# Filler matmuls that keep the TensorE clock up through the short path, and an earlier `low(0)` in the expert phase

A Trainium2 kernel in raw Bass, reviewed for correctness before it was run.

## The reference

~~~python
import numpy as np
import jax
import jax.numpy as jnp
def _softmax(x, axis=-1):
    return jax.nn.softmax(x, axis=axis)
def _gelu(x):
    return jax.nn.gelu(x, approximate=True)
def _silu(x):
    return jax.nn.silu(x)
def _sigmoid(x):
    return jax.nn.sigmoid(x)
def _layernorm(x, axis=-1, eps=1e-05):
    m = jnp.mean(x, axis=axis, keepdims=True)
    v = jnp.var(x, axis=axis, keepdims=True)
    return (x - m) / jnp.sqrt(v + eps)
def _scatter_add(tgt, idx, src, axis=0):
    return tgt.at[idx].add(src)
def _segment_sum(src, seg, n):
    return jax.ops.segment_sum(src, seg, n)
kernel_name = 'mk_xattn_ffn_d1_seqx_r2_94b504'
def setup_inputs(seed: int=0):
    np.random.seed(seed)
    _w = jnp.asarray
    def _rec_inputs():
        import jax
        import jax.numpy as jnp
        _rk = jax.random.key(seed)
        x = -0.0002928 + 1 * jax.random.normal(jax.random.fold_in(_rk, 1), (32, 256, 512), jnp.float32)
        _lenS = 256 - jax.random.randint(jax.random.fold_in(_rk, 7), (32,), 0, max(1, 256 // 4) + 1, jnp.int32)
        _lenS2 = 256 - jax.random.randint(jax.random.fold_in(_rk, 8), (32,), 0, max(1, 256 // 4) + 1, jnp.int32)
        _ctx_1024P = jax.random.normal(jax.random.fold_in(_rk, 11), (32, 16, 512), jnp.float32)
        _ctx_1024c = jax.random.dirichlet(jax.random.fold_in(_rk, 511), 0.3 * jnp.ones((16,), jnp.float32), (32, 256))
        _ctx_1024t = jnp.einsum('bsk,bkd->bsd', _ctx_1024c, _ctx_1024P)
        _ctx_1024t = _ctx_1024t * jax.lax.rsqrt(jnp.mean(jnp.square(_ctx_1024t)) + 1e-12) * 0.953939
        ctx_1024 = -1.39393e-06 + 0.999914 * (_ctx_1024t + 0.3 * jax.random.normal(jax.random.fold_in(_rk, 611), (32, 256, 512), jnp.float32))
        _validS = jnp.arange(256)[None, :] < _lenS[:, None]
        _validS2 = jnp.arange(256)[None, :] < _lenS2[:, None]
        _causal = jnp.tril(jnp.ones((256, 256), dtype=bool))
        mask_BxS2_bf1 = jnp.ones((32, 256), dtype=bool)
        mask_BxSxS2_bk0 = jnp.logical_not(jnp.broadcast_to(_validS2[:, None, :], (32, 256, 256)))
        return (x, ctx_1024, mask_BxS2_bf1, mask_BxSxS2_bk0)
    x, ctx_1024, mask_BxS2_bf1, mask_BxSxS2_bk0 = _rec_inputs()
    def _L0_xattn_setup():
        import math
        import jax, jax.numpy as jnp
        import numpy as np
        NUM_HEADS = 16
        EMBED_DIM = 512
        HEAD_DIM = EMBED_DIM // NUM_HEADS
        N, S = (2, 1024)
        def _mha(Q, K, V, Wq, Wk, Wv, Wo, padding_mask, attention_mask):
            n, s, e = Q.shape
            q = (Q @ Wq.T).reshape(n, s, NUM_HEADS, HEAD_DIM).transpose(0, 2, 1, 3)
            k = (K @ Wk.T).reshape(n, s, NUM_HEADS, HEAD_DIM).transpose(0, 2, 1, 3)
            v = (V @ Wv.T).reshape(n, s, NUM_HEADS, HEAD_DIM).transpose(0, 2, 1, 3)
            scores = jnp.einsum('nhqd,nhkd->nhqk', q, k) / math.sqrt(HEAD_DIM)
            neg_inf = jnp.float32(-jnp.inf)
            pm = padding_mask[:, None, :, None]
            scores = jnp.where(pm, scores, neg_inf)
            scores = jnp.where(attention_mask[:, None, :, :], scores, neg_inf)
            attn = jax.nn.softmax(scores, axis=-1)
            attn = jnp.where(jnp.isnan(attn), 0.0, attn)
            out = jnp.einsum('nhqk,nhkd->nhqd', attn, v)
            out = out.transpose(0, 2, 1, 3).reshape(n, s, e)
            out = out @ Wo.T
            return out
        key = jax.random.key(seed)
        ks = jax.random.split(key, 7)
        scale = 1.0 / math.sqrt(EMBED_DIM)
        Q = jax.random.normal(ks[0], (N, S, EMBED_DIM), dtype=jnp.float32)
        K = jax.random.normal(ks[1], (N, S, EMBED_DIM), dtype=jnp.float32)
        V = jax.random.normal(ks[2], (N, S, EMBED_DIM), dtype=jnp.float32)
        Wq = jax.random.normal(ks[3], (EMBED_DIM, EMBED_DIM), dtype=jnp.float32) * scale
        Wk = jax.random.normal(ks[4], (EMBED_DIM, EMBED_DIM), dtype=jnp.float32) * scale
        Wv = jax.random.normal(ks[5], (EMBED_DIM, EMBED_DIM), dtype=jnp.float32) * scale
        Wo = jax.random.normal(ks[6], (EMBED_DIM, EMBED_DIM), dtype=jnp.float32) * scale
        padding_mask = jnp.ones((N, S), dtype=bool)
        attention_mask = jnp.broadcast_to(jnp.tril(jnp.ones((S, S), dtype=bool)), (N, S, S))
        return {'Q': Q, 'K': K, 'V': V, 'Wq': Wq, 'Wk': Wk, 'Wv': Wv, 'Wo': Wo, 'padding_mask': padding_mask, 'attention_mask': attention_mask}
    _L0_xattn_all = _L0_xattn_setup()
    _L0_xattn_in = {k: v for k, v in _L0_xattn_all.items() if k in ('Wq', 'Wk', 'Wv', 'Wo')}
    del _L0_xattn_all
    def _L0_ffn_setup():
        import math
        import jax, jax.numpy as jnp
        import numpy as np
        D_CONTENT = 512
        D_POSITION = 32
        NUM_TILES = 8
        BATCH = 8
        SEQ = 1024
        def make_pe(seq_len, d_pos):
            pos = jnp.arange(seq_len, dtype=jnp.float32)[:, None]
            div = jnp.exp(jnp.arange(0, d_pos, 2, dtype=jnp.float32) * (-math.log(10000.0) / d_pos))
            ang = pos * div
            pe = jnp.zeros((seq_len, d_pos), dtype=jnp.float32)
            pe = pe.at[:, 0::2].set(jnp.sin(ang))
            pe = pe.at[:, 1::2].set(jnp.cos(ang))
            return pe
        key = jax.random.key(seed)
        k1, k2, k3, k4 = jax.random.split(key, 4)
        x = jax.random.normal(k1, (BATCH, SEQ, D_CONTENT), dtype=jnp.float32)
        tile_sigs = jax.random.normal(k2, (NUM_TILES, D_POSITION), dtype=jnp.float32)
        lim = 1.0 / math.sqrt(D_CONTENT)
        W = jax.random.uniform(k3, (NUM_TILES, D_CONTENT, D_CONTENT), minval=-lim, maxval=lim, dtype=jnp.float32)
        b = jax.random.uniform(k4, (NUM_TILES, D_CONTENT), minval=-lim, maxval=lim, dtype=jnp.float32)
        return {'x': x, 'tile_sigs': tile_sigs, 'W': W, 'b': b}
    _L0_ffn_all = _L0_ffn_setup()
    _L0_ffn_in = {k: v for k, v in _L0_ffn_all.items() if k in ('tile_sigs', 'W', 'b')}
    del _L0_ffn_all
    return {'x': x, 'ctx_1024': ctx_1024, 'mask_BxS2_bf1': mask_BxS2_bf1, 'mask_BxSxS2_bk0': mask_BxSxS2_bk0, 'L0_xattn_Wq': _L0_xattn_in['Wq'], 'L0_xattn_Wk': _L0_xattn_in['Wk'], 'L0_xattn_Wv': _L0_xattn_in['Wv'], 'L0_xattn_Wo': _L0_xattn_in['Wo'], 'L0_ffn_tile_sigs': _L0_ffn_in['tile_sigs'], 'L0_ffn_W': _L0_ffn_in['W'], 'L0_ffn_b': _L0_ffn_in['b']}
def reference(x, ctx_1024, mask_BxS2_bf1, mask_BxSxS2_bk0, L0_xattn_Wq, L0_xattn_Wk, L0_xattn_Wv, L0_xattn_Wo, L0_ffn_tile_sigs, L0_ffn_W, L0_ffn_b):
    import jax
    import jax.numpy as jnp
    def _L0_xattn_ref(Q, K, V, Wq, Wk, Wv, Wo, padding_mask, attention_mask):
        import math
        import jax, jax.numpy as jnp
        import numpy as np
        NUM_HEADS = 16
        EMBED_DIM = 512
        HEAD_DIM = EMBED_DIM // NUM_HEADS
        N, S = (2, 1024)
        def _mha(Q, K, V, Wq, Wk, Wv, Wo, padding_mask, attention_mask):
            n, s, e = Q.shape
            q = (Q @ Wq.T).reshape(n, s, NUM_HEADS, HEAD_DIM).transpose(0, 2, 1, 3)
            k = (K @ Wk.T).reshape(n, s, NUM_HEADS, HEAD_DIM).transpose(0, 2, 1, 3)
            v = (V @ Wv.T).reshape(n, s, NUM_HEADS, HEAD_DIM).transpose(0, 2, 1, 3)
            scores = jnp.einsum('nhqd,nhkd->nhqk', q, k) / math.sqrt(HEAD_DIM)
            neg_inf = jnp.float32(-jnp.inf)
            pm = padding_mask[:, None, :, None]
            scores = jnp.where(pm, scores, neg_inf)
            scores = jnp.where(attention_mask[:, None, :, :], scores, neg_inf)
            attn = jax.nn.softmax(scores, axis=-1)
            attn = jnp.where(jnp.isnan(attn), 0.0, attn)
            out = jnp.einsum('nhqk,nhkd->nhqd', attn, v)
            out = out.transpose(0, 2, 1, 3).reshape(n, s, e)
            out = out @ Wo.T
            return out
        return _mha(Q, K, V, Wq, Wk, Wv, Wo, padding_mask, attention_mask)
    def _L0_ffn_ref(x, tile_sigs, W, b):
        import math
        import jax, jax.numpy as jnp
        import numpy as np
        D_CONTENT = 512
        D_POSITION = 32
        NUM_TILES = 8
        BATCH = 8
        SEQ = 1024
        def make_pe(seq_len, d_pos):
            pos = jnp.arange(seq_len, dtype=jnp.float32)[:, None]
            div = jnp.exp(jnp.arange(0, d_pos, 2, dtype=jnp.float32) * (-math.log(10000.0) / d_pos))
            ang = pos * div
            pe = jnp.zeros((seq_len, d_pos), dtype=jnp.float32)
            pe = pe.at[:, 0::2].set(jnp.sin(ang))
            pe = pe.at[:, 1::2].set(jnp.cos(ang))
            return pe
        B, S, D = x.shape
        P = tile_sigs.shape[1]
        pe = make_pe(S, P)
        scores = jnp.einsum('sp,tp->st', pe, jnp.sign(tile_sigs))
        idx = jnp.argmax(scores, axis=-1)
        y_all = jnp.einsum('bsd,tod->bsto', x, W) + b
        idx4 = jnp.broadcast_to(idx[None, :, None, None], (B, S, 1, D))
        out = jnp.take_along_axis(y_all, idx4, axis=2)[:, :, 0]
        return out
    x = x + _L0_xattn_ref(_layernorm(x, axis=-1), ctx_1024, ctx_1024, L0_xattn_Wq, L0_xattn_Wk, L0_xattn_Wv, L0_xattn_Wo, mask_BxS2_bf1, mask_BxSxS2_bk0)
    x = x + _L0_ffn_ref(_layernorm(x, axis=-1), L0_ffn_tile_sigs, L0_ffn_W, L0_ffn_b)
    return x
_drawn_inputs = setup_inputs
def setup_inputs(seed=0):
    import zlib
    import numpy as np
    out = dict(_drawn_inputs(seed))
    spreads = {}
    factors = {'L0_ffn_b': 2.862}
    for name, (base, spread) in spreads.items():
        noise = np.random.default_rng([zlib.crc32(name.encode()), seed]).standard_normal(out[name].shape)
        drawn = base * np.exp(spread * noise) if base else spread * noise
        out[name] = jnp.asarray(drawn.astype(out[name].dtype))
    for name, factor in factors.items():
        out[name] = (out[name] * factor).astype(out[name].dtype)
    return out
~~~

## The kernel before

This version passed the check below.

Parts that the change does not touch are left out, as marked.

~~~python
from contextlib import ExitStack
import numpy as np
import concourse.bass as bass
from concourse import mybir
F32 = mybir.dt.float32
F32R = mybir.dt.float32r
I32 = mybir.dt.int32
U32 = mybir.dt.uint32
U8 = mybir.dt.uint8
U16 = mybir.dt.uint16
BF16 = mybir.dt.bfloat16
ALU = mybir.AluOpType
ACT = mybir.ActivationFunctionType
AX = mybir.AxisListType
P = 128
B, S, DM = 32, 256, 512
H, DH = 16, 32
KC = DM // P
HG = P // DH
BK = 64
NBLKS = S // BK
SCALE = float(DH) ** -0.5
EPS = 1e-5
BIG = 3e38
FLOOR = -1e38
TINY = 1e-30
NE, DP = 8, 32
PB = P // B
NR = (S + NE * (PB - 1)) // PB
OOB = 1 << 20
CHOOSE = (P, NE, NE, NE * NE, 1, 2)
SLOTS = (PB * NR, NR)
# ... lines 33 to 43 left out
class Drains:
    def __init__(self, names, bank_of, signals):
        self.names, self.bank_of, self.signals = names, bank_of, signals
    def count(self, names, bank):
        return self.signals * sum(bank in self.bank_of(n) for n in names)
    def before(self, i, name, bank):
        return i * self.count(self.names, bank) + self.count(self.names[:self.names.index(name)], bank)
    def after(self, i, name, bank):
        return self.before(i, name, bank) + self.signals
# ... lines 53 to 58 left out
A_BANK = {"K": 0, "KT": 1, "Q0": 0, "Q1": 1, "Q2": 0, "Q3": 1, "V": 0, "PV0": 0, "PV1": 1, "PV2": 1, "PV3": 0,
# ... lines 60 to 99 left out
def kernel_program(nc, x, x_t, ctx_t, mask, pad, wq, wk, wv, wo, sigs_t, wf, bf, ident_d, choose_d, slots_d, place_d, pe_t, out):
    y_rows = nc.dram_tensor("y_scratch", (B * S, DM), F32, kind="Internal").ap()
    x_quarters = nc.dram_tensor("x_scratch", (KC * B, S, P), F32, kind="Internal").ap()
    top = ExitStack()
    with top:
        def sb(name, shape, dt=F32, stack=top):
            return stack.enter_context(nc.sbuf_tensor(name, shape, dt))
        def sem(name):
            return top.enter_context(nc.semaphore(name))
        pS = top.enter_context(nc.psum_tensor("pS", [P, 2, 2 * 512], F32))
        pT = top.enter_context(nc.psum_tensor("pT", [P, 2, 512], F32))
        pA = top.enter_context(nc.psum_tensor("pA", [P, 2, 512], F32))
# ... lines 112 to 116 left out
        short_flag = sb("short_flag", [1, 1], I32)
        ones = sb("ones", [P, P])
        expert_at = sb("expert_at", [P, 2], I32)
        position_of = sb("position_of", [1, NR, PB], I32)
# ... lines 121 to 130 left out
        attn_stack = ExitStack()
        w_hi = {n: sb(f"w{n}_hi", [P, KC, DM], F32R, attn_stack) for n in "qkv"}
        w_lo = {n: sb(f"w{n}_lo", [P, KC, DM], F32R, attn_stack) for n in "qkv"}
        w_hi["o"] = sb("wo_hi", [P, KC, DM], F32R, attn_stack)
        w_lo["o"] = sb("wo_lo", [P, KC, DM], F32R, attn_stack)
        FULL = f = Form(1, NBLKS)
# ... lines 137 to 164 left out
        SHORT = h = Short()
# ... lines 166 to 223 left out
        FIRST_FREE, LATER_FREE, LAST_FREE = (0, 1, 2, 4, 5), (6, 7), (3,)
        wf_loaded = [sem(f"wf_loaded_{t}") for t in range(NE)]
        wf_hi_ready = sem("wf_hi_ready")
        HIGH_ORDER = (0, 1, 2, 4, 5, 6, 7, 3)
# ... lines 228 to 247 left out
        ident_rounded = sem("ident_rounded")
        ones_set = sem("ones_set")
        half_set = sem("half_set")
        wk_loaded = [sem(f"wk_loaded_{c}") for c in range(KC)]
# ... lines 252 to 267 left out
        FOUND = 3 + 5
        MATCHED = FOUND + 10
# ... lines 270 to 359 left out
        def store_rows(sp, rows, batch, half, ring):
            sp.dma_start(y_rows[rows, :], y_biased[:, ring, :]).then_inc(y_stored[ring], 16)
            dst = x_quarters.rearrange("(i b) s f -> b s i f", i=KC)
            sp.dma_start(dst[batch, half * P:(half + 1) * P] if isinstance(batch, int) else
                         dst[batch, half * P:(half + 1) * P].rearrange("a s i f -> (a s) i f"),
                         y_normal[:, ring, :].rearrange("p (i f) -> p i f", i=KC)).then_inc(y_stored[ring], 16)
        def full_sync(sp, f):
            c = f.c
            def load_x(g, q):
                row = sp.snap(g * (c * P) + q * P) if not isinstance(g, int) else g * c * P + q * P
                if not (isinstance(g, int) and g == 0):
                    b, count = f.output_read(g - 1, q)
                    wait(sp, all_a_drained[b], count)
                sp.dma_start(f.x_sb[:, q, :], x[bass.ds(row, P), :]).then_inc(all_x_loaded[q], 16)
            def first_batch(g):
# ... lines 375 to 467 left out
        def full_scalar(act, f):
# ... lines 469 to 473 left out
            def xt_high(g, q):
                act.wait_ge(all_xt_done, g * c + q + 1)
                act.copy(f.xt_hi[:, :, q * P:(q + 1) * P], pT[:, q % 2, :].rearrange("p (c n) -> p c n", c=KC))\
                    .then_inc(all_xt_hi_ready, 1)
            def k_copy(g, t):
# ... lines 479 to 508 left out
            def pt_copy(i, q):
                for n in range(f.nbk):
                    act.wait_ge(pt_done, (i * c + q) * f.nbk + n + 1)
                    for b in range(2):
                        act.copy(f.pt[:, n, 4 * b:4 * b + 4, :].rearrange("p r n -> p (r n)"), pT[:, b, :])\
                            .then_inc(all_t_drained[b], 2)
            def normalise(g, q):
# ... lines 516 to 520 left out
            def ot_high(i, q):
                act.wait_ge(all_ot_done, i * c + q + 1)
                wait(act, op_done, i * c + q)
                act.copy(f.ot_hi[:].rearrange("p c n -> p (c n)"), pT[:, q % 2, :]).then_inc(ot_hi_ready, 1)
            def group(i):
                ctx_high(i)
# ... lines 527 to 545 left out
        def full_vector(dve, f):
# ... lines 547 to 556 left out
            def xt_low(g, q):
                dve.wait_ge(all_xt_hi_ready, g * c + q + 1)
                t = slice(q * P, (q + 1) * P)
                dve.tensor_tensor(f.xt_lo[:, :, t], pT[:, q % 2, :].rearrange("p (c n) -> p c n", c=KC),
                                  f.xt_hi[:, :, t].bitcast(F32), ALU.subtract).then_inc(all_t_drained[q % 2], 2)
            def mask_scores(i, q):
# ... lines 563 to 565 left out
                for k in range(f.nbk):
# ... lines 567 to 569 left out
                    dve.tensor_tensor(f.s_sb[:, k, :].rearrange("p (h k) -> p h k", h=H),
                                      pS[:, ring, :].rearrange("p (h k) -> p h k", h=H),
                                      f.bias[:, q, k:k + 1, :].broadcast_to([P, H, BK]), ALU.add).then_inc(all_s_drained, 1)
                dve.wait_ge(all_s_drained, (n + 1) * f.nbk)
# ... lines 574 to 600 left out
            def ot_low(i, q):
                dve.wait_ge(ot_hi_ready, i * c + q + 1)
                dve.tensor_tensor(f.ot_lo[:].rearrange("p c n -> p (c n)"), pT[:, q % 2, :],
                                  f.ot_hi[:].rearrange("p c n -> p (c n)").bitcast(F32), ALU.subtract)\
                    .then_inc(all_t_drained[q % 2], 2)
# ... lines 606 to 610 left out
            def y_moments(i, q):
                n = i * c + q
                b, count = f.output_read(i, q)
                dve.wait_ge(all_a_drained[b], count)
                dve.bn_stats(f.y_stat[:, q % 2, :], y_sb[:, q % 2, 0:DM]).then_inc(y_stat_ready, 1)
                wait(dve, y_ready, n - 1)
# ... lines 617 to 636 left out
        def full_tensor(pe, f):
# ... lines 638 to 644 left out
            def a_copied(i, name):
                b = a_banks(name)[0]
                pe.wait_ge(all_a_drained[b], f.a.after(i, name, b))
            def three(dst, lhs, rhs, k, last):
                for n, (a, b) in enumerate(((0, 0), (0, 1), (1, 0))):
                    mm = pe.matmul(dst, lhs[a], rhs[b], start=(k == 0 and n == 0), stop=(last and n == 2))
                return mm
            def transpose_x(i, q):
# ... lines 653 to 655 left out
                for k in range(KC):
                    mm = pe.transpose(pT[:, b, k * P:(k + 1) * P], f.xn[:, q, k * P:(k + 1) * P], ident[:])
                mm.then_inc(all_xt_done, 1)
            def project_k(i, t):
# ... lines 660 to 662 left out
                for k in range(KC):
                    mm = three(pA[:, b, :], (f.ctx_hi[:, k, s, :].rearrange("p s k -> p (s k)"),
                                             f.ctx_lo[:, k, s, :].rearrange("p s k -> p (s k)")),
                               (w_hi["k"][:, k, :], w_lo["k"][:, k, :]), k, k == KC - 1)
                mm.then_inc(all_k_done, 1)
            def transpose_k(i, t):
# ... lines 669 to 673 left out
            def project_v(i):
                for t in range(f.nt):
                    b = a_free(i, f"V{t}")
                    s = slice(2 * t, 2 * t + 2)
                    for k in range(KC):
                        mm = three(pA[:, b, :], (f.ctx_hi[:, k, s, :].rearrange("p s k -> p (s k)"),
                                                 f.ctx_lo[:, k, s, :].rearrange("p s k -> p (s k)")),
                                   (w_hi["v"][:, k, :], w_lo["v"][:, k, :]), k, k == KC - 1)
                    mm.then_inc(all_v_done, 1)
            def project_q(i, m):
# ... lines 684 to 688 left out
                for k in range(KC):
                    mm = three(pA[:, b, 0:c * P], (w_hi["q"][:, k, m * P:(m + 1) * P], w_lo["q"][:, k, m * P:(m + 1) * P]),
                               (f.xt_hi[:, k, :], f.xt_lo[:, k, :]), k, k == KC - 1)
                mm.then_inc(all_q_done, 1)
            def scores(i, q):
                for n in range(f.nbk):
# ... lines 695 to 697 left out
                    for m in range(KC):
# ... lines 699 to 702 left out
                        for g2 in range(2):
                            half = slice(g2 * 64, (g2 + 1) * 64)
                            mm = pe.matmul(pS[:, ring, g2 * 512 + m * P:g2 * 512 + (m + 1) * P],
                                           f.qt[half, m, q * P:(q + 1) * P],
                                           f.kd[half, (q // 2) * f.nbk + n, m, :], start=True, stop=True)
                    mm.then_inc(all_s_done, 1)
            def transpose_p(i, q):
                pe.wait_ge(all_exp_ready, i * c + q + 1)
                for n in range(f.nbk):
                    for b in range(2):
                        t_free(i, f"PT{q}.{n}", b)
                        for r in range(4):
                            k = 4 * b + r
                            mm = pe.transpose(pT[:, b, r * P:(r + 1) * P], f.s_sb[:, n, k * P:(k + 1) * P], ident[:])
                    mm.then_inc(pt_done, 1)
            def weigh_v(i, q):
# ... lines 719 to 728 left out
            def transpose_o(i, q):
# ... lines 730 to 733 left out
                for k in range(KC):
                    mm = pe.transpose(pT[:, b, k * P:(k + 1) * P], f.o_sb[:, k * P:(k + 1) * P], ident[:])
                mm.then_inc(all_ot_done, 1)
            def project_o(i, q):
                b = a_free(i, f"OP{q}")
                pe.wait_ge(all_t_drained[q % 2], f.t.after(i, f"OT{q}", q % 2))
                for k in range(KC):
                    mm = three(pA[:, b, :], (f.ot_hi[:, k, :], f.ot_lo[:, k, :]), (w_hi["o"][:, k, :], w_lo["o"][:, k, :]),
                               k, k == KC - 1)
                mm.then_inc(op_done, 1)
# ... lines 744 to 831 left out
        def short_gpsimd(pool, h):
# ... lines 833 to 872 left out
            def normalise_p(t):
                pool.wait_ge(inv_ready, t + 1)
                p = h.s_sb[:, t % h.c, :].rearrange("p (h k) -> p h k", h=H)
                pool.tensor_tensor(p, p, h.row[:, t % h.c, 3, :].unsqueeze(2).broadcast_to([P, H, BK]), ALU.mult)\
                    .then_inc(p_ready, 1)
            pool.memset(ones[:], 1.0).then_inc(ones_set, 1)
            pool.memset(neg_half[:], -0.5).then_inc(half_set, 1)
            pool.memset(h.vd[:, 0], 0.0).then_inc(zeroed, 1)
# ... lines 881 to 892 left out
            for c in range(KC):
                ins = pool.tensor_tensor(w_lo["o"][:, c, :], wo_raw[:, c * DM:(c + 1) * DM],
                                         w_hi["o"][:, c, :].bitcast(F32), ALU.subtract)
            ins.then_inc(w_lo_ready["o"], 1)
            def tiles():
# ... lines 898 to 925 left out
        def short_scalar(act, h):
            def bank(b):
                return pS[:, 1, b * 512:(b + 1) * 512]
            def ctx_high(g):
                act.wait_ge(ctx_loaded, 16 * h.nb * (g + 1))
# ... lines 931 to 940 left out
            def kt_copy(g):
# ... lines 942 to 944 left out
                for j in range(HG):
                    r = slice(j * DH, (j + 1) * DH)
                    src = pS[r, 1, 512:1024].rearrange("p (c s k) -> p c s k", c=KC, s=2)
                    for s in range(2):
                        ins = act.copy(h.kd[r, g % 2, s, :, (j % 2) * BK:(j % 2 + 1) * BK], src[:, :, s, :])
# ... lines 950 to 966 left out
            def pt_copy(t):
                for b in range(2):
                    act.wait_ge(pt_done, 2 * t + b + 1)
                    act.copy(h.pt[:, 4 * b:4 * b + 4, :].rearrange("p r n -> p (r n)"), pT[:, b, :]).then_inc(p_copied, 1)
            def ot_high(t):
                act.wait_ge(pv_done, t + 1)
# ... lines 973 to 980 left out
            def w_high(n, raw, loaded, c):
                act.wait_ge(loaded, 16)
                act.copy(w_hi[n][:, c, :], raw[:, c * DM:(c + 1) * DM]).then_inc(w_hi_ready[n], 1)
            act.dma_start(sig[:], sigs_t).then_inc(chosen_loaded, 16)
            act.dma_start(pe_sb[:], pe_t).then_inc(chosen_loaded, 16)
# ... lines 986 to 999 left out
            act.wait_ge(wv_loaded, 16)
            act.copy(w_hi["v"][:].rearrange("p c n -> p (c n)"), wv_raw[:]).then_inc(w_hi_ready["v"], 1)
            q_copy(0, 0)
            act.wait_ge(wo_loaded, 16)
            act.copy(w_hi["o"][:].rearrange("p c n -> p (c n)"), wo_raw[:]).then_inc(w_hi_ready["o"], 1)
            q_copy(0, 1)
            q_copy(0, 2)
# ... lines 1007 to 1059 left out
        def short_vector(dve, h):
# ... lines 1061 to 1067 left out
            def shift_scores(t):
                wait(dve, pt_done, 2 * (t + 1 - h.c))
                dve.wait_ge(s_done, t + 1)
                s = pS[:, 0, :].rearrange("p (h k) -> p h k", h=H)
                dve.tensor_reduce(h.row[:, t % h.c, 0, :], s, AX.X, ALU.max).then_inc(max_ready, 1)
                dve.wait_ge(max_ready, t + 1)
# ... lines 1074 to 1078 left out
            def mask_scores(t):
# ... lines 1080 to 1085 left out
                dve.tensor_tensor(h.s_sb[:, t % h.c, :].rearrange("p (h k) -> p h k", h=H),
                                  pS[:, 0, :].rearrange("p (h k) -> p h k", h=H),
                                  h.bias[:, t % (2 * h.c):t % (2 * h.c) + 1, :].bitcast(F32).broadcast_to([P, H, BK]), ALU.add)\
                    .then_inc(s_drained, 1)
# ... lines 1090 to 1123 left out
            def done(ins):
                step[0] += 1
                ins.then_inc(rv, 1)
                dve.wait_ge(rv, step[0])
            def low(n, raw):
                dve.wait_ge(w_hi_ready[n], 1)
                dve.tensor_tensor(w_lo[n][:].rearrange("p c n -> p (c n)"), raw[:],
                                  w_hi[n][:].rearrange("p c n -> p (c n)").bitcast(F32), ALU.subtract)\
                    .then_inc(w_lo_ready[n], 1)
            def low_part(n, raw, c):
                dve.wait_ge(w_hi_ready[n], c + 1)
                dve.tensor_tensor(w_lo[n][:, c, :], raw[:, c * DM:(c + 1) * DM], w_hi[n][:, c, :].bitcast(F32), ALU.subtract)\
                    .then_inc(w_lo_ready[n], 1)
            def experts_wide(a):
# ... lines 1138 to 1158 left out
            for c in range(KC):
                part = wq_raw[:, c * DM:(c + 1) * DM]
                dve.scalar_tensor_tensor(part, pT[:, 0, :], -1.0 / DM, part, ALU.mult, ALU.add).then_inc(wq_centred, 1)
            for c in range(KC):
                low_part("q", wq_raw, c)
# ... lines 1164 to 1187 left out
            done(dve.tensor_copy(expert_of[:], started[:]))
            low("v", wv_raw)
            dve.wait_ge(early_sum, 1)
            dve.tensor_scalar(short_flag[:], pA[0:1, 1, 300:301], 0.0, None, ALU.is_equal).then_inc(flag_ready, 1)
            mask_scores(0)
            dve.wait_ge(rp, 3)
            done(dve.tensor_scalar(rows_f[:, 0, :], pT[:, 1, NR:2 * NR], c_batch, None, ALU.add))
            done(dve.tensor_scalar(rows_f[:, 1, :], pT[:, 1, 0:NR], -float(OOB), float(OOB), ALU.mult, ALU.add))
            done(dve.tensor_copy(gather_rows[:], rows_f[:, 0, :]))
            done(dve.tensor_tensor(scatter_rows[:], rows_f[:, 0, :], rows_f[:, 1, :], ALU.add))
# ... lines 1198 to 1223 left out
        def short_tensor(pe, h):
            def three(dst, lhs, rhs, k):
                for n, (a, b) in enumerate(((0, 0), (0, 1), (1, 0))):
                    mm = pe.matmul(dst, lhs[a], rhs[b], start=(k == 0 and n == 0), stop=(k == KC - 1 and n == 2))
                return mm
            def free_bank(b, count):
                wait(pe, q_drained[b], count)
                return pS[:, 1, b * 512:(b + 1) * 512]
            def keys(part, g, k):
                return part[:, g % 2, k].rearrange("p s k -> p (s k)")
            def project_k(g):
                pe.wait_ge(ctx_lo_ready, g + 1)
                dst = free_bank(0, 3 * g)
                for k in range(KC):
                    if g == 0:
                        pe.wait_ge(w_lo_ready["k"], k + 1)
                    mm = three(dst, (keys(h.ctx_hi, g, k), keys(h.ctx_lo, g, k)), (w_hi["k"][:, k, :], w_lo["k"][:, k, :]), k)
                mm.then_inc(k_done, 1)
            def transpose_k(g):
                dst = free_bank(1, 4 * g)
                pe.wait_ge(q_drained[0], 3 * g + 1)
                if g == 0:
                    pe.wait_ge(ident_loaded, 16)
                for m in range(KC):
                    mm = pe.transpose(dst[:, m * P:(m + 1) * P], h.k_sb[:, m * P:(m + 1) * P], ident[:])
                mm.then_inc(kt_done, 1)
            def project_q(g, m):
                if g > 0:
                    pe.wait_ge(xt_lo_ready, KC * (g + 1))
                dst = free_bank(m % 2, (3 * g + 1, 4 * g + 1, 3 * g + 2, 4 * g + 2)[m])
                for k in range(KC):
                    if g == 0 and m == 0:
                        pe.wait_ge(xt_lo_ready, k + 1)
                        pe.wait_ge(w_lo_ready["q"], k + 1)
                    mm = three(dst, (w_hi["q"][:, k, m * P:(m + 1) * P], w_lo["q"][:, k, m * P:(m + 1) * P]),
                               (h.xt_hi[:, k, :], h.xt_lo[:, k, :]), k)
                mm.then_inc(q_done, 1)
            def project_v(g):
                dst = free_bank(1, 4 * g + 3)
                if g == 0:
                    pe.wait_ge(w_lo_ready["v"], 1)
                for k in range(KC):
                    mm = three(dst, (keys(h.ctx_hi, g, k), keys(h.ctx_lo, g, k)), (w_hi["v"][:, k, :], w_lo["v"][:, k, :]), k)
                mm.then_inc(v_done, 1)
            def scores(t):
                g, q = divmod(t, h.c)
                wait(pe, s_drained, t)
                if q == 0:
                    pe.wait_ge(q_drained[0], 3 * g + 3)
                    pe.wait_ge(q_drained[1], 4 * g + 3)
                biased = h.masked_on_pe(t)
                if biased:
                    pe.wait_ge(ident_rounded, 1)
                    pe.wait_ge(bias_ready, t + 1)
                    r = t % (2 * h.c)
                    for g2 in range(2):
                        pe.matmul(pS[:, 0, g2 * 512:(g2 + 1) * 512].rearrange("p (h k) -> p h k", h=H // 2), ident_r[:],
                                  h.bias[:, r:r + 1, :].broadcast_to([P, H // 2, BK]), start=True, stop=False)
                for m in range(KC):
                    for g2 in range(2):
                        half = slice(g2 * 64, (g2 + 1) * 64)
                        mm = pe.matmul(pS[:, 0, g2 * 512 + m * P:g2 * 512 + (m + 1) * P],
                                       h.qt[half, g % 2, m, q * P:(q + 1) * P], h.kd[half, g % 2, q // 2, m, :],
                                       start=not biased, stop=not biased or m == KC - 1)
                mm.then_inc(s_done, 1)
            def transpose_p(t):
                pe.wait_ge(p_ready, t + 1)
                for b in range(2):
                    wait(pe, p_copied, 2 * (t - 1) + b + 1)
                    for r in range(4):
                        k = 4 * b + r
                        mm = pe.transpose(pT[:, b, r * P:(r + 1) * P], h.s_sb[:, t % h.c, k * P:(k + 1) * P], ident[:])
                    mm.then_inc(pt_done, 1)
            def weigh_v(t):
                g, q = divmod(t, h.c)
                wait(pe, ot_lo_ready, t)
                if q == 0:
                    pe.wait_ge(q_drained[1], 4 * g + 4)
                for m in range(KC):
                    if m % 2 == 0:
                        pe.wait_ge(p_copied, 2 * t + m // 2 + 1)
                    for e in range(2):
                        mm = pe.matmul(pA[e * 64:(e + 1) * 64, 0, m * P:(m + 1) * P], h.vd[:, g % 2, q // 2, 2 * m + e, :],
                                       h.pt[:, 2 * m + e, :], start=True, stop=True)
                mm.then_inc(pv_done, 1)
            def project_o(t):
                if t == 0:
                    pe.wait_ge(w_lo_ready["o"], 1)
                wait(pe, added, t)
                pe.wait_ge(ot_lo_ready, t + 1)
                for k in range(KC):
                    mm = three(pA[:, 1, :], (h.ot_hi[:, k, :], h.ot_lo[:, k, :]), (w_hi["o"][:, k, :], w_lo["o"][:, k, :]), k)
                mm.then_inc(op_done, 1)
            project_k(0)
            pe.wait_ge(rv, 3)
            for n in range(2):
                mm = pe.matmul(pA[:, n, 0:NE], pe_sb[:, n * P:(n + 1) * P], sgn[:, 2, :], start=True, stop=True)
            mm.then_inc(rp, 1)
            transpose_k(0)
            pe.wait_ge(ones_set, 1)
            for c in range(KC):
                pe.wait_ge(wq_loaded[c], 16)
                mm = pe.matmul(pT[:, 0, :], ones[:], wq_raw[:, c * DM:(c + 1) * DM], start=(c == 0), stop=(c == KC - 1))
            mm.then_inc(wq_summed, 1)
            pe.wait_ge(rv, FOUND)
            oh = [rt[:, 2, n, :] for n in range(2)]
            pe.matmul(pA[:, 0, 256:256 + NE], ones[:], oh[0], start=True, stop=False)
            pe.matmul(pA[:, 0, 256:256 + NE], ones[:], oh[1], start=False, stop=True)
            pe.matmul(pA[:, 1, 64:64 + NE], c_before, oh[0], start=True, stop=True)
            pe.matmul(pA[:, 1, 128:128 + NE], ones[:], oh[0], start=True, stop=False)
            pe.matmul(pA[:, 1, 128:128 + NE], c_before, oh[1], start=False, stop=True).then_inc(rp, 1)
            for m in range(KC):
                project_q(0, m)
            pe.wait_ge(rv, MATCHED)
            for k in range(2 * PB):
                n, i = divmod(k, PB)
                mm = pe.matmul(pT[:, 1, 0:2 * NR].rearrange("p (a n) -> p a n", a=2), place[:, i * P:(i + 1) * P].bitcast(BF16),
                               match[:, n, :, i * NR:(i + 1) * NR], start=(k == 0), stop=(k == 2 * PB - 1))
            mm.then_inc(rp, 1)
            pe.wait_ge(early_max, 1)
            pe.matmul(pA[0:1, 1, 300:301], early[:], ones[:, 0:1], start=True, stop=True).then_inc(early_sum, 1)
            scores(0)
            project_k(1)
            project_v(0)
            scores(1)
            transpose_k(1)
            project_q(1, 0)
            def tiles():
                for t in range(h.tiles):
                    g, q = divmod(t, h.c)
                    transpose_p(t)
                    if h.scores_first(t):
                        scores(t + 2)
                    if t > 0:
                        project_o(t - 1)
                    if h.scores_late(t):
                        scores(t + 2)
                    weigh_v(t)
                    if t == h.tiles - 1:
                        for _ in range(8):
                            pe.matmul(pS[:, 1, 0:512], w_hi["o"][:, 0, 0:P], w_hi["o"][:, 0, :], start=True, stop=True)
                    if q == 0 and g + 1 < h.groups:
                        project_q(g + 1, 1)
                        project_q(g + 1, 2)
                    if q == 1 and g + 1 < h.groups:
                        project_q(g + 1, 3)
                    if q == 2 and g + 1 < h.groups:
                        project_v(g + 1)
                    if q == 2 and g + 2 < h.groups:
                        project_k(g + 2)
                    if q == 3 and g + 2 < h.groups:
                        transpose_k(g + 2)
                        project_q(g + 2, 0)
                project_o(h.tiles - 1)
            return tiles
        R = 6
        xq = sb("xq", [P, R, DM])
        yg = sb("yg", [P, R, DM])
        x2t = sb("x2t", [P, 2, DM])
        x2_hi = sb("x2_hi", [P, 2, DM], F32R)
        x2_lo = sb("x2_lo", [P, 2, DM], F32R)
        y2 = sb("y2", [P, 3, DM])
        gathered = [sem(f"gathered_{r}") for r in range(R)]
        quartered = [sem(f"quartered_{r}") for r in range(R)]
        x2t_ready = sem("x2t_ready")
        x2_hi_ready = sem("x2_hi_ready")
        x2_lo_ready = sem("x2_lo_ready")
        f_done = sem("f_done")
        y2_ready = sem("y2_ready")
        scattered = [sem(f"scattered_{r}") for r in range(3)]
        def gather_quarters(eng, j, quarters):
            r = j % R
            wait(eng, x2t_ready, j + 1 - R)
            _, at = nc.values_load_multi_w_load_instructions(
                position_of[0:1, j, quarters.start:quarters.stop], engines=[eng.engine], min_val=0, max_val=S - 1,
                skip_runtime_bounds_check_because="a position comes from a one-hot product with the numbers 0 to 255")
            for s, n in zip(at, quarters):
                eng.dma_start(xq[:, r, n * P:(n + 1) * P],
                              x_quarters[:, bass.ds(s, 1), :].rearrange("p a f -> p (a f)")).then_inc(quartered[r], 16)
        def experts_sync(sp):
            sp.wait_ge(positions_known, 1)
            for j in range(NR):
                gather_quarters(sp, j, range(PB))
        def experts_gpsimd(pool):
            last_row = pool.to_reg(B * S - 1)
            def gather(j):
                r = j % R
                wait(pool, y2_ready, j + 1 - R)
                pool.indirect_dma_start(yg[:, r, :], None, y_rows,
                                        bass.IndirectOffsetOnAxis(ap=gather_rows[:, j:j + 1], axis=0))\
                    .then_inc(gathered[r], 16)
            def scatter(j):
                pool.wait_ge(y2_ready, j + 1)
                pool.indirect_dma_start(out, bass.IndirectOffsetOnAxis(ap=scatter_rows[:, j:j + 1], axis=0),
                                        y2[:, j % 3, :], None, bounds_check=last_row, oob_is_err=False)\
                    .then_inc(scattered[j % 3], 16)
            for b in range(2):
                pool.wait_ge(y_stored[b], 32 * SHORT.tiles // 2)
            for j in range(R - 1):
                gather(j)
            for j in range(NR):
                if j + R - 1 < NR:
                    gather(j + R - 1)
                scatter(j)
            for r in range(3):
                pool.wait_ge(scattered[r], 16 * len(range(r, NR, 3)))
        def experts_scalar(act):
            def high(j):
                act.wait_ge(x2t_ready, j + 1)
                wait(act, f_done, j - 1)
                act.copy(x2_hi[:, j % 2, :], x2t[:, j % 2, :]).then_inc(x2_hi_ready, 1)
            for j in range(NR):
                high(j)
        def experts_vector(dve):
            def transpose(j):
                r = j % R
                dve.wait_ge(quartered[r], 16 * PB * (j // R) + 16 * PB)
                wait(dve, x2_lo_ready, j - 1)
                dve.transpose(x2t[:, j % 2, :].rearrange("p (c g b) -> p c g b", c=KC, g=PB),
                              xq[:, r, :].rearrange("p (g c a) -> p c g a", g=PB, c=KC)).then_inc(x2t_ready, 1)
            def low(j):
                dve.wait_ge(x2_hi_ready, j + 1)
                dve.tensor_tensor(x2_lo[:, j % 2, :], x2t[:, j % 2, :], x2_hi[:, j % 2, :].bitcast(F32), ALU.subtract)\
                    .then_inc(x2_lo_ready, 1)
            def finish(j):
                dve.wait_ge(f_done, j + 1)
                if j >= 3:
                    dve.wait_ge(scattered[j % 3], 16 * (j // 3))
                dve.wait_ge(gathered[j % R], 16 * (j // R) + 16)
                dve.tensor_tensor(y2[:, j % 3, :], pA[:, j % 2, :], yg[:, j % R, :], ALU.add).then_inc(y2_ready, 1)
            dve.wait_ge(wf_lo_pool, 2)
            dve.wait_ge(wf_lo_dve, 2)
            dve.sem_inc(wf_lo_ready, 3)
            expert_low(dve, 4)
            expert_low(dve, 5)
            transpose(0)
            transpose(1)
            expert_low(dve, 6)
            low(0)
            for j in range(NR):
                if j + 1 < NR:
                    low(j + 1)
                if j + 2 < NR:
                    transpose(j + 2)
                if j == 0:
                    expert_low(dve, 7)
                    expert_low(dve, 3).then_inc(wf_lo_ready, NE - 3)
                finish(j)
        def experts_tensor(pe):
            def at(k, n):
                return R * k + n, n % R
            def expert(k, n):
                j, r = at(k, n)
                e = pe.value_load(expert_of[0:1, bass.ds(j, 1)], min_val=0, max_val=NE - 1)
                pe.wait_ge(wf_lo_ready, e + 1)
                return e
            def expert_matmul(e, r, rows, part, c, first, last):
                o = (part * KC + c) * DM
                w = wf_hl[:, bass.ds(e, 1), o:o + DM].rearrange("p a n -> p (a n)")
                return pe.matmul(pA[:, r % 2, :], rows[:, r % 2, c * P:(c + 1) * P], w, start=first, stop=last)
            def product(k, n, e):
                j, r = at(k, n)
                wait(pe, y2_ready, j - 1)
                pe.wait_ge(x2_hi_ready, j + 1)
                for part in range(2):
                    for c in range(KC):
                        expert_matmul(e, r, x2_hi, part, c, part == 0 and c == 0, False)
                pe.wait_ge(x2_lo_ready, j + 1)
                for c in range(KC):
                    mm = expert_matmul(e, r, x2_lo, 0, c, False, c == KC - 1)
                mm.then_inc(f_done, 1)
            def body(k, n):
                product(k, n, expert(k, n))
            turns = NR // R
            for n in range(R):
                body(0, n)
            with pe.Fori(1, turns) as k:
                for n in range(R):
                    body(k, n)
            for n in range(NR - R * turns):
                body(turns, n)
        with nc.Block() as block:
            def prologue_over(eng):
                for r in range(3):
                    eng.wait_ge(x_loaded[r], 16)
                eng.wait_ge(ident_loaded, 16)
                eng.wait_ge(zeroed, 4)
                eng.wait_ge(bias_ready, SHORT.c)
                eng.wait_ge(mom_ready, 3)
                eng.wait_ge(scale_ready, 2)
                eng.wait_ge(ctx_lo_ready, 2)
                eng.wait_ge(xt_lo_ready, 2 * KC)
                eng.wait_ge(w_lo_ready["k"], KC)
                eng.wait_ge(w_lo_ready["q"], KC)
                eng.wait_ge(w_lo_ready["v"], 1)
                eng.wait_ge(w_lo_ready["o"], 1)
                eng.wait_ge(q_drained[0], 5)
                eng.wait_ge(q_drained[1], 5)
                eng.wait_ge(s_done, 2)
                eng.wait_ge(shifted, 2)
                eng.wait_ge(exp_ready, 1)
                eng.wait_ge(p_ready, 1)
                eng.wait_ge(rv, MATCHED + 8)
            def either(eng, short_part, full_part):
                eng.wait_ge(flag_ready, 1)
                short = eng.value_load(short_flag[0:1, 0:1], min_val=0, max_val=1)
                with eng.If(short == 1):
                    short_part()
                with eng.Else():
# ... lines 1533 to 1577 left out
def kernel(**inputs):
# ... lines 1579 to 1606 left out
    for name, v in arrays.items():
        v = c(v)
        feeds[f"in_{name}"] = v
        args.append(nc.dram_tensor(f"in_{name}", v.shape, mybir.dt.from_np(v.dtype), kind="ExternalInput").ap())
    out = nc.dram_tensor("out_0_dram", (B * S, DM), F32, kind="ExternalOutput").ap()
# ... lines 1612 to 1615 left out
~~~

## The change

The TensorE clock drops when the array sits idle. The change adds a helper, `keep_clock`, that issues throw-away matmuls into a PSUM bank nobody needs at that moment. It is called at the start, after the expert routing sums, during the last attention tile, and after the last output projection while the expert rows go through DRAM. In the expert phase `low(0)` moves ahead of `transpose(1)`, so that the first expert product can start sooner.

~~~diff
--- before.py
+++ after.py
@@ -1313,15 +1313,19 @@
                 pe.wait_ge(ot_lo_ready, t + 1)
                 for k in range(KC):
                     mm = three(pA[:, 1, :], (h.ot_hi[:, k, :], h.ot_lo[:, k, :]), (w_hi["o"][:, k, :], w_lo["o"][:, k, :]), k)
                 mm.then_inc(op_done, 1)
+            def keep_clock(count, dst, lhs, rhs):
+                for _ in range(count):
+                    pe.matmul(dst, lhs, rhs, start=True, stop=True)
+            pe.wait_ge(ones_set, 1)
+            keep_clock(11, pT[:, 1, 0:P], ones[:], ones[:])
             project_k(0)
             pe.wait_ge(rv, 3)
             for n in range(2):
                 mm = pe.matmul(pA[:, n, 0:NE], pe_sb[:, n * P:(n + 1) * P], sgn[:, 2, :], start=True, stop=True)
             mm.then_inc(rp, 1)
             transpose_k(0)
-            pe.wait_ge(ones_set, 1)
             for c in range(KC):
                 pe.wait_ge(wq_loaded[c], 16)
                 mm = pe.matmul(pT[:, 0, :], ones[:], wq_raw[:, c * DM:(c + 1) * DM], start=(c == 0), stop=(c == KC - 1))
             mm.then_inc(wq_summed, 1)
@@ -1331,8 +1335,9 @@
             pe.matmul(pA[:, 0, 256:256 + NE], ones[:], oh[1], start=False, stop=True)
             pe.matmul(pA[:, 1, 64:64 + NE], c_before, oh[0], start=True, stop=True)
             pe.matmul(pA[:, 1, 128:128 + NE], ones[:], oh[0], start=True, stop=False)
             pe.matmul(pA[:, 1, 128:128 + NE], c_before, oh[1], start=False, stop=True).then_inc(rp, 1)
+            keep_clock(9, pT[:, 1, :], w_hi["k"][:, 0, 0:P], w_hi["k"][:, 0, :])
             for m in range(KC):
                 project_q(0, m)
             pe.wait_ge(rv, MATCHED)
             for k in range(2 * PB):
@@ -1359,10 +1364,9 @@
                     if h.scores_late(t):
                         scores(t + 2)
                     weigh_v(t)
                     if t == h.tiles - 1:
-                        for _ in range(8):
-                            pe.matmul(pS[:, 1, 0:512], w_hi["o"][:, 0, 0:P], w_hi["o"][:, 0, :], start=True, stop=True)
+                        keep_clock(8, pT[:, 0, :], w_hi["o"][:, 0, 0:P], w_hi["o"][:, 0, :])
                     if q == 0 and g + 1 < h.groups:
                         project_q(g + 1, 1)
                         project_q(g + 1, 2)
                     if q == 1 and g + 1 < h.groups:
@@ -1374,8 +1378,9 @@
                     if q == 3 and g + 2 < h.groups:
                         transpose_k(g + 2)
                         project_q(g + 2, 0)
                 project_o(h.tiles - 1)
+                keep_clock(76, pT[:, 0, :], w_hi["o"][:, 0, 0:P], w_hi["o"][:, 0, :])
             return tiles
         R = 6
         xq = sb("xq", [P, R, DM])
         yg = sb("yg", [P, R, DM])
@@ -1456,11 +1461,11 @@
             dve.sem_inc(wf_lo_ready, 3)
             expert_low(dve, 4)
             expert_low(dve, 5)
             transpose(0)
+            low(0)
             transpose(1)
             expert_low(dve, 6)
-            low(0)
             for j in range(NR):
                 if j + 1 < NR:
                     low(j + 1)
                 if j + 2 < NR:
~~~

## The check

The check is the build for the chip, then a run in the instruction-level simulator with its race detector on. The run must end, and the outputs must be finite and agree with the reference within bounds. The ways it can end:

A. it passes
B. a data race: two accesses to the same memory (SBUF, PSUM or DRAM) that nothing orders, a PSUM bank conflict among them
C. a semaphore race: a wait that different increments can meet, or an increment or clear that is not ordered with a wait and can change what the wait sees
D. deadlock or hang: instructions wait on each other for ever, whether the build finds the cycle, the simulator stops, or the run times out
E. NaN or inf turns up in an output or on the way
F. wrong values: finite, but they differ from the reference by more than the check allows
G. a read of memory that was never written or still holds another tile's data, or an access out of bounds
H. the build refuses the kernel: no space, an operand or instruction that the hardware rules do not allow, or a check of the builder such as low-precision accumulation
I. the chip stops the program with an error

## The review, before the run

The filler results are never read. The risks are therefore PSUM overlap with real data, operands that are not yet or no longer valid, and the new DVE order.

**First filler, `keep_clock(11, pT[:, 1, 0:P], ones[:], ones[:])`.** `pe.wait_ge(ones_set, 1)` now stands before it, and Pool's memset of `ones` does not wait for PE in the lines shown. Bank 1 of `pT` is next used by the second filler and then by the `match` matmuls, all on the same in-order engine. DVE reads that bank only after `rp` reaches 3. Safe.

**Second filler, `keep_clock(9, pT[:, 1, :], w_hi["k"]...)`.** `project_k(0)` has already waited for `w_lo_ready["k"]` up to KC, so `w_hi["k"]` is complete. Both operands are F32R. The filler precedes the `match` group, whose first matmul has `start=(k == 0)`. No leftover sum can enter. Safe.

**Third filler, eight matmuls into `pT[:, 0, :]` at the last tile.** ACT's `pt_copy(t)` reads that bank. `weigh_v(t)` waits for `p_copied` at `2 * t + 2` when m = 2, so both copies are finished. The operand `w_hi["o"]` is still live, because `project_o(h.tiles - 1)` comes later and its `op_done` covers these reads. Safe.

**`low(0)` before `transpose(1)`.** It needs `x2_hi_ready` 1, which ACT's `high(0)` gives after `x2t_ready` 1 from `transpose(0)`. `wait(act, f_done, -1)` is vacuous. In the code shown, nothing ACT needs for `high(0)` comes from `transpose(1)` or `expert_low(dve, 6)`. No cycle seen.

**Fourth filler, `keep_clock(76, pT[:, 0, :], w_hi["o"][:, 0, 0:P], w_hi["o"][:, 0, :])`.** The PSUM side is fine: the expert phase accumulates in `pA`, and its transposes go from SBUF to SBUF. The SBUF operand is the weak point.

`w_hi["o"]` belongs to `attn_stack`, whose memory is reused by the expert weights `wf_hl`. The allocation of `wf_hl` is not shown, but the sizes leave little choice. Each expert holds 2 * KC * DM fp32 values, 16 KiB per partition, so eight take 128 KiB. The attention weights take 8 x 8 = 64 KiB. The expert row buffers (`xq`, `yg`, `x2t`, `x2_hi`, `x2_lo`, `y2`) take 42 KiB. The sum, 234 KiB, exceeds the roughly 208 KiB that the Trainium skill's SBUF page calls usable.

Counted from the base of `attn_stack`:
- expert 0 covers hi q and hi k;
- expert 1 covers hi v and lo q;
- expert 2 covers lo k and lo v;
- expert 3 covers exactly `wo_hi` and `wo_lo`.

This matches `FIRST_FREE, LATER_FREE, LAST_FREE = (0, 1, 2, 4, 5), (6, 7), (3,)`. Expert 3 is last because it must wait for the last output projection.

The natural release is `mm.then_inc(op_done, 1)` in the last `project_o`. The 76 matmuls come after that increment and signal nothing. The next PE increment shown is `f_done`. A wait of expert 3's writes for `f_done` could deadlock: `expert_low(dve, 3)` precedes `finish(0)`, and `wf_lo_ready` must reach e + 1 before a product with expert 3 or later runs.

So the high split of expert 3 is free to run while PE still reads the same bytes. At about 213 ns per 512 columns warm, the fillers last about 16 us. A 1 MiB load takes about 5 us with its fixed cost, so the accesses overlap in time as well. The discarded result keeps the output right, but a race detector sees a PE read against an unordered write.

What remains open is whether an unseen barrier or PE signal stands between `either` and the experts. Nothing shown suggests one. This last call deserves the least trust.

Chances: A 17%, B 74%, C 2%, D 2%, E 1%, F 1%, G 2%, H 1%, I 0%.

Forecast: B.

## The result

The version read memory that it had not written, or went out of bounds.

~~~text
RuntimeError: Attempt to read data for sbuf tensor wo_hi (id: 29) accessed memory that's potentially conflicting with
  - wf_hl (line 106, 
~~~

## The repair

A later version passed the same check. Against the failing version:

~~~diff
--- before.py
+++ after.py
@@ -1373,19 +1373,19 @@
                         project_q(g + 1, 3)
                     if q == 2 and g + 1 < h.groups:
                         project_v(g + 1)
                     if q == 2 and g + 2 < h.groups:
                         project_k(g + 2)
                     if q == 3 and g + 2 < h.groups:
                         transpose_k(g + 2)
                         project_q(g + 2, 0)
                 project_o(h.tiles - 1)
-                keep_clock(76, pT[:, 0, :], w_hi["o"][:, 0, 0:P], w_hi["o"][:, 0, :])
+                keep_clock(82, pT[:, 0, 0:P], ones[:], ones[:])
             return tiles
         R = 6
         xq = sb("xq", [P, R, DM])
         yg = sb("yg", [P, R, DM])
         x2t = sb("x2t", [P, 2, DM])
         x2_hi = sb("x2_hi", [P, 2, DM], F32R)
         x2_lo = sb("x2_lo", [P, 2, DM], F32R)
         y2 = sb("y2", [P, 3, DM])
         gathered = [sem(f"gathered_{r}") for r in range(R)]
~~~

## Why

The fault is the last added line of `tiles()` in `short_tensor`: `keep_clock(76, pT[:, 0, :], w_hi["o"][:, 0, 0:P], w_hi["o"][:, 0, :])`. It reads `wo_hi` after the last real use of that tensor, when its bytes can already have passed to the expert weights `wf_hl`.

`wo_hi` is allocated with `sb("wo_hi", [P, KC, DM], F32R, attn_stack)`, so its memory is released with `attn_stack`. The tool message names `wo_hi` as the tensor being read and `wf_hl` as one potentially in conflict with it, which points to shared bytes.

The sizes show where. Each attention weight takes 4 * 512 * 4 bytes, which is 8 KiB per partition. In allocation order, hi q, k, v and lo q, k, v fill 0 to 48 KiB, `wo_hi` 48 to 56 and `wo_lo` 56 to 64. One expert takes 16 KiB, the high part first, by `o = (part * KC + c) * DM`. If `wf_hl` starts where the attention weights started, expert 3 lies at 48 to 64 KiB and its high part covers `wo_hi`. `LAST_FREE = (3,)` fits that, but the allocation itself is left out above.

The order of events on PE is:
1. `project_o(h.tiles - 1)` ends with `mm.then_inc(op_done, 1)`, the last PE signal shown before the fillers.
2. The 76 matmuls follow and signal nothing.
3. The next PE increment shown is `f_done`, in the first expert product.

Nothing shown makes a writer of expert 3 wait for the fillers. A wait for `f_done` is not shown and could deadlock: a product with expert 3 or later waits for `wf_lo_ready` to reach `e + 1`, and in the code shown that count needs `expert_low(dve, 3)`, which stands before `finish(0)`. Once an access through `wf_hl` takes the bytes, a filler that still names `wo_hi` reads memory that is another tensor's. The simulator refuses that read, which makes the result G rather than a reported race.

The repair changes one line, to `keep_clock(82, pT[:, 0, 0:P], ones[:], ones[:])`. The new operands cure the fault. `ones` is allocated on the `top` stack, not on `attn_stack`, Pool's memset is the one write of it shown, and PE has passed `pe.wait_ge(ones_set, 1)` long before. After the repair no PE instruction shown reads `w_hi["o"]` after the last `op_done`. This removes the late read and does not merely silence the check.

The narrower destination `pT[:, 0, 0:P]` follows from `ones` being 128 columns wide. The count 82 sets only how long the filler runs. Neither has to do with the fault.

The other three `keep_clock` calls and the move of `low(0)` remain in the version that passed, so they are not at fault. The eight fillers that read the same `w_hi["o"]` at the last tile stand before the last `project_o`, whose `op_done` covers them on the in-order engine.

The evidence does not settle which of the 76 matmuls tripped, whether the weight load or a high or low split took the bytes first, or which wait releases expert 3. The tool text breaks off after `wf_hl (line 106, `.

## On a chip

In the code shown the fault would probably do no harm to the output on a chip: the filler only reads SBUF, its product goes to `pT[:, 0, :]`, and no shown line of the expert phase reads that bank. This rests on the kernel's code, part of which is left out, and was not run on a chip.

## The review in hindsight

The review named the cause and chose another letter. The deciding step was "The 76 matmuls come after that increment and signal nothing", joined to the layout count that puts expert 3 on `wo_hi` and `wo_lo`. The tool message names `wo_hi` and the expert weights `wf_hl`, and the repair changes only that call.

The letter went wrong at "a race detector sees a PE read against an unordered write". That assumed the overlap would be reported as two unordered accesses to one memory. `wo_hi` and `wf_hl` are two tensors with different lifetimes: the `attn_stack` argument in the `sb("wo_hi", ...)` line shows that the first gives up its bytes. A simulator that refuses reads of bytes held by another tensor objects to a stale `wo_hi` read as such. Asking which check meets a late read through the old name would have moved weight to G, which got 2%.

The duration of "about 16 us" applies a rate measured for bf16 to F32R operands without support. The missing order between the accesses does not depend on it; the claim that they overlap in time does.

## What to carry to other kernels

When instructions are added after the last real use of a buffer, check the operands they read as closely as the place they write. A discarded result does not make a read of released memory acceptable to the check. Find the increment that releases the buffer: a reader after it is outside that increment's protection. For filler work, prefer operands from memory that lives for the whole kernel, as the repair does with `ones`, and still check what writes that memory and when.
